# A change to a kernel

A Trainium2 kernel in raw Bass. Each change is traced through the code before it is run; then its result is given, and at the end why.

## The inputs

From the reference program:

~~~python
kernel_name = 'mk_xattn_ffn_d1_seqx_r2_4e2d91'
~~~

The reference program's inputs, by name, type and shape:

~~~text
x: float32 [8, 512, 2048]
ctx_4096: float32 [8, 512, 2048]
L0_xattn_Wt: float32 [512, 512]
L0_xattn_Wp: float32 [512, 512]
L0_xattn_Wg: float32 [512, 512]
L0_xattn_Wz: float32 [512, 64]
L0_xattn_gn_w: float32 [512]
L0_xattn_gn_b: float32 [512]
L0_ffn_up: float32 [16, 128, 512]
L0_ffn_down: float32 [16, 512, 128]
L0_ffn_perm: int32 [2048]
~~~

## The kernel

This version passes the check below. Parts that the changes do not touch are left out, as marked.

~~~python
from collections import Counter, defaultdict
from contextlib import ExitStack
import concourse.bass as bass
from concourse import mybir
F32 = mybir.dt.float32
F32R = mybir.dt.float32r
I32 = mybir.dt.int32
U32 = mybir.dt.uint32
ALU = mybir.AluOpType
ACT = mybir.ActivationFunctionType
AXIS = mybir.AxisListType
B = 8
C = 512
D = 2048
P = 128
NT = C // P
# ... lines 17 to 21 left out
NRAW = 3
NFB = 6
TURN = [(15.9, 19.0, 22.3, 25.5)] + [(13.5, 17.7, 22.8, 30.65)] + [(13.5, 17.7, 22.2, 27.8)] * 5
SBT = 5
# ... lines 26 to 31 stand in the diff
S_LOAD = (-13, -10, -7, -2.8, -1, 3.2, 4.8, 6.8)
YHEADS = {1: (8, 9), 2: (4, 5, 6, 7)}
S_FIRST = ((-5.9, -4.9, -3.9, -2.9), (-9.9, -7.9, -5.9, -3.9))
S_LATE = {4: 2.55, 5: 2.8, 6: 3.3, 7: 4.4}
def units(i):
# ... lines 37 to 40 left out
    half = [8 * (i % 2) + h for h in range(8)]
    if i == 2:
        half = half[6:] + half[:6]
    ws = [(h, [i - 2, i - 1]) for h in half]
    if i == B - 1:
        rest = [8 * ((i + 1) % 2) + h for h in range(8)]
# ... lines 47 to 53 stand in the diff
        self.at = {}
    def up(self, signal, *key, sem=None, by=1):
        sem = sem or signal
        assert (signal, *key) not in self.at, (signal, key)
        self.n[sem] += by
        self.at[(signal, *key)] = (sem, self.n[sem])
        return (sem, self.n[sem])
    def dma(self, signal, *key, sem=None, count=1):
        return self.up(signal, *key, sem=sem, by=16 * count)
def plan():
    n = Counts()
    at, order, free, slot = n.at, [], {}, {}
# ... lines 66 to 68 left out
    def put(t, stage, *a):
        tasks.append((t, len(tasks), stage, a))
    def take(*buffers):
        return [t for k in buffers for t in held.pop(k, [])]
    def give(token, *buffers):
        for k in buffers:
            held[k].append(token)
    def ring(what, size):
        k = nxt[what] % size
        nxt[what] += 1
        return k
    def banks(k):
        return ("PP", k, 0), ("PP", k, 1)
# ... lines 82 to 166 left out
        n.dma("sb", i, sem="sbt")
# ... lines 168 to 200 left out
        for ot in range(NT + 1):
            n.up("mvy", i, ot)
        order.append(("aggr_y", i))
    def load_wph(i):
        free["wphl", i] = take(("HX",))
        n.dma("wphl", i)
        order.append(("load_wph", i))
    def load_wpl(i):
        u = parts(i)[1]
        free["wpll", i] = take(("R", u, 0), ("R", u, 1))
        n.dma("wpll", i)
        order.append(("load_wpl", i))
# ... lines 213 to 223 stand in the diff
        if ot == blocks(i) - 1:
            u = parts(i)[1]
            give(t, ("HX",), ("R", 0, 0), ("R", 0, 1))
            give(t, *([("R", u, 0), ("R", u, 1)] if i else [("G", 0), ("G", 1)]))
        order.append(("v_mm", i, ot))
    def v_att(i, ot):
        if ot == 0:
            free["att", i] = take(("att",))
# ... lines 232 to 283 stand in the diff
    def g_bank(i):
        return (3, 1) if i == 0 else (1, 1)
    def g_mean_mm(i):
        free["gm", i] = take(("PP", *g_bank(i)))
        give(n.up("gmm", i, 0), ("att",), *([("half",)] if i >= LOCAL else []))
        order.append(("g_mean_mm", i))
    def g_mean(i):
# ... lines 291 to 293 left out
    def g_var_mm(i):
        n.up("gmm", i, 1)
        order.append(("g_var_mm", i))
    def g_var_a(i):
# ... lines 298 to 300 left out
    def g_root(i):
# ... lines 302 to 304 left out
    def g_var_b(i):
# ... lines 306 to 310 left out
    def mean_x1(i):
# ... lines 312 to 360 left out
    def xln2(i, ct, half=None):
# ... lines 362 to 385 left out
    def load_raw(h):
        sem = f"rh{h}" if h in YHEADS[1] + YHEADS[2] else f"rw{h % 2}"
# ... lines 388 to 487 left out
        for pr in range(2):
# ... lines 489 to 506 left out
    for pr in range(2):
        put(10.5 + 0.1 * pr, fold_hi, pr)
        put(10.7 + 0.1 * pr, fold_lo, pr)
    for k, h in enumerate((10, 11, 12, 13, 14, 15, 0, 1, 2, 3)):
        t = 17 + 1.8 * k
        put(t, load_raw, h)
# ... lines 513 to 519 stand in the diff
    kept = []
    for i in range(B):
        s0 = base[i]
        nb = blocks(i)
        local = i >= LOCAL
        y0, v0, f0 = s0 + 16, s0 + 32, s0 + 32 + nb
        first = i == 0
# ... lines 527 to 542 left out
        for q in range(NQ):
            for ct in range(NT):
                t = s0 + 6 + 2.1 * ct + 0.4 * q + (1.9 if ct == 3 else 0)
                t = 10.4 + 1.4 * ct + 0.22 * q if first else s0 + 11 + 2.1 * ct + 0.5 * q if i == 1 else t
                put(t, bn_x, i, ct, q)
        if first:
            for ct in range(NT):
                put(5.4 + 1.7 * ct, load_x, i, ct)
        put(y0 + 2.2 + late, aggr_x, i)
# ... lines 552 to 558 stand in the diff
        for q, t in enumerate((y0 - 1, y0 + 1.2, y0 + 2.6, y0 + 4.6)):
            for ct in range(NT):
                put(t + 0.25 * ct + late, row_c, i, q, ct)
                put(y0 - 1.5 + 2.4 * q + 0.5 * ct + 2 * late, add_c, i, q, ct)
        put(y0 + 5.8 + late, sum_c, i)
        put(y0 + 5.9 + late, store_sum, i)
        put(y0 + (7.1 if local else 7.6 + late), spread_sum, i)
        for c1 in range(NT):
# ... lines 567 to 588 stand in the diff
            for pr in range(2):
                t = y0 + 4 * q + 2 * pr + (3 if (i, q, pr) == (2, 3, 0) else 2)
# ... lines 591 to 593 left out
        if i:
            put(s0 + 12.5 if i > LOCAL else y0 + 1, load_wph, i)
            put(y0 + 12.1, load_wpl, i)
        for ot in range(nb):
# ... lines 598 to 618 stand in the diff
        put(e + 0.9, shift_x1, i)
        put(e + 1.8, turn_sd, i)
        put(e + 1.9, store_sd, i)
        put(f0 + 43 if last else f0 + 29.5 if i == 0 else e + 5, spread_sd, i)
        for ct in range(NT):
            for half in range(2 if last else 0):
                put(e + 1.1 + 1.5 * (4 * half + ct), xln2, i, ct, half)
# ... lines 626 to 677 left out
    for t, _, stage, a in sorted(tasks, key=lambda t: t[:2]):
# ... lines 679 to 682 left out
class Passed:
    def __init__(self, engine, sems):
        self.engine, self.sems, self.seen = engine, sems, {}
    def wait_ge(self, sem, value):
        if self.seen.get(sem, 0) < value:
            self.seen[sem] = value
            self.engine.wait_ge(self.sems[sem], value)
# ... lines 690 to 692 left out
def build_in(nc, ctx, x, cx, xT, cT, Wt, WpT, Wg, WpS, WgS, WzT, gnw, gnb, up, down, perm, outs):
    def sb(name, shape, dt=F32):
        return ctx.enter_context(nc.sbuf_tensor(name, shape, dt))
    def f32(ap):
        return ap.bitcast(F32)
    order, at, free, slot, total = plan()
    S = {name: ctx.enter_context(nc.semaphore("s_" + name)) for name in total}
    PP = [ctx.enter_context(nc.psum_tensor(f"PP{k}", [P, 2, 512], F32)) for k in range(4)]
# ... lines 701 to 703 left out
    HX = sb("HX", [P, 4, 512], F32R)
    RAW = [sb(f"RAW{k}", [P, 4, 512]) for k in range(NRAW)]
    WC = sb("WC", [P, 2, NT, C], F32R)
    WW = [sb(f"WW{k}", [P, 4, 512], F32R) for k in range(2)]
    GG = sb("GG", [P, 4, 512], F32R)
    G = [GG[:, 2 * k:2 * k + 2, :] for k in range(2)]
    FB = sb("FB", [P, NFB, 512])
    SMM = sb("SMM", [P, 4, 512])
    SM = [SMM[:, 2 * k:2 * k + 2, :].rearrange("p a n -> p (a n)").rearrange("p (r k c) -> p k r c", r=4, k=2)
# ... lines 713 to 721 stand in the diff
    half = sb("half", [P, 2, NT])
    bn1 = sb("bn1", [P, NT, NQ * 6])
# ... lines 724 to 730 left out
    rs = sb("rs", [P, 3, NT])
# ... lines 732 to 741 left out
    gm = sb("gm", [P, 2, NT])
    sm = sb("sm", [P, 6, NT])
# ... lines 744 to 750 stand in the diff
    def cols(k):
        return slice(k * W, (k + 1) * W)
    def part(k):
        return slice(k * P, (k + 1) * P)
    def raw_tile(h):
        name, k = slot["rw", h][0]
        return FB[:, k:k + 2, :] if name == "FB" else RAW[k][:, 2 * (h % 2):2 * (h % 2) + 2, :]
    def s_bank(c1):
        return PP[c1 // 2][:, c1 % 2, :]
# ... lines 760 to 764 left out
    def h_tile(f, p, lo):
        name, *k = slot["h", f, p]
        if name == "HX":
            return HX[:, 2 * lo:2 * lo + 2, :]
        return R[k[0]][:, 4 * k[1] + 2 * lo:4 * k[1] + 2 * lo + 2, :]
    def rows_of(f):
        return FB[:, slot["fb", f], :]
    def w_tile(w):
# ... lines 773 to 780 stand in the diff
        name, k = slot["tb", i, q][0]
        t = FB[:, 0:4, :] if name == "FB" else SMM[:] if name == "SM" else RAW[k][:]
# ... lines 783 to 789 left out
    def tensor(eng):
        pe = Passed(eng, S)
        for stage, *a in order:
# ... lines 793 to 833 left out
            elif stage == "v_mm":
# ... lines 835 to 837 left out
                pe.wait_ge(*(at["wphl", i] if i else at["wph",]))
                pe.wait_ge(*at["sevh", i, NT - 1])
                for j, l in enumerate((HX, wpl_unit(i))):
                    if j:
                        pe.wait_ge(*(at["wpll", i] if i else at["wpl",]))
                    for c1 in range(NT):
                        eng.matmul(s_bank(ot), l[:, c1, part(ot)], R[0][:, c1, :], start=(c1 == 0 and j == 0),
                                   stop=False)
                pe.wait_ge(*at["sevl", i, NT - 1])
                for c1 in range(NT):
                    t = eng.matmul(s_bank(ot), HX[:, c1, part(ot)], R[0][:, 4 + c1, :], start=False,
# ... lines 849 to 863 stand in the diff
                for t in free["gm", i]:
                    pe.wait_ge(*t)
                pe.wait_ge(*at["avg", 3])
                pe.wait_ge(*at["mvy", i, NT])
# ... lines 868 to 875 stand in the diff
                pe.wait_ge(*at["gst", i, "sum"])
                eng.matmul(g_bank(i)[:, 8:12], avg[:], sm[:, 2, :], start=True, stop=True).then_inc(S["gmm"], 1)
# ... lines 878 to 883 left out
                g, wt, pp = G[f % 2], w_tile(w), PP[slot["up", f, p]]
# ... lines 885 to 908 left out
    def scalar(eng):
        act = Passed(eng, S)
        for stage, *a in order:
            if stage == "fold_hi":
                pr = a[0]
# ... lines 914 to 929 stand in the diff
                eng.copy(HX[:], RAW[slot["wp"]][:]).then_inc(S["wph"], 1)
            elif stage == "s_hi":
# ... lines 932 to 936 left out
            elif stage == "y_hi":
# ... lines 938 to 941 left out
                eng.copy(R[slot["y", i, q]][:, 0:4, :], RAW[slot["c", i, q]][:]).then_inc(S["yhi"], 1)
            elif stage == "row_c":
# ... lines 944 to 950 left out
                eng.activation(FB[:, CJ, :], RAW[slot["c", i, q]][:, ct, :], ACT.Identity, scale=1.0,
                               accum_out=sxc[:, ct, q:q + 1]).then_inc(S["cs"], 1)
            elif stage == "y_ev":
# ... lines 954 to 957 left out
                eng.copy(Z[:, 2 * pr:2 * pr + 2, cols(q)], PP[2 + pr][:]).then_inc(S["yev"], 1)
            elif stage == "s_evh":
                i, c1 = a
                act.wait_ge(*at["sfix", i, c1])
                act.wait_ge(*at["rs1", i])
                if c1 == 0:
                    for t in free["sev", i]:
# ... lines 965 to 970 stand in the diff
                cs = slice(hf * 1024, (hf + 1) * 1024)
                act.wait_ge(*at["nm1", i, 1])
# ... lines 973 to 982 left out
                eng.activation(junk, Z[:, ct, cs], ACT.Square, bias=nm1[:, 1, ct:ct + 1], scale=1.0,
                               accum_out=sq[:, ct, hf:hf + 1]).then_inc(S["sq"], 1)
            elif stage == "xln2":
                i, ct, half = a
# ... lines 987 to 990 left out
                eng.activation(Z[:, ct, cs], Z[:, ct, cs], ACT.Identity, bias=nm2[:, ct:ct + 1],
                               scale=rs[:, 1, ct:ct + 1]).then_inc(S["xln2"], 1)
            elif stage == "g_hi":
# ... lines 994 to 997 left out
                eng.copy(G[f % 2][:, 0, :], rows_of(f)).then_inc(S["ghi"], 1)
# ... lines 999 to 1006 left out
    def vector(eng):
        dve = Passed(eng, S)
        for stage, *a in order:
            if stage == "constants":
                eng.memset(half[:, 0, :], -0.5).then_inc(S["half"], 1)
                eng.memset(half[:, 1, :], 0.5).then_inc(S["half"], 1)
# ... lines 1013 to 1016 left out
                eng.memset(every[:], 1.0 / 64).then_inc(S["avg"], 1)
                eng.memset(colc[:], 0.0).then_inc(S["zero"], 1)
# ... lines 1019 to 1026 stand in the diff
                eng.tensor_tensor(GG[:, 2:4, :], FB[:, 4:6, :], f32(HX[:, 2:4, :]),
                                  ALU.subtract).then_inc(S["abl"], 1)
            elif stage == "s_dot":
# ... lines 1030 to 1049 stand in the diff
                dve.wait_ge(*at["wch", pr])
                eng.tensor_tensor(WC[:, 1, 2 * pr:2 * pr + 2, :], PP[2 + pr][:],
                                  f32(WC[:, 0, 2 * pr:2 * pr + 2, :]), ALU.subtract).then_inc(S["wcl"], 1)
# ... lines 1053 to 1056 left out
            elif stage == "aggr_x":
# ... lines 1058 to 1066 left out
                eng.tensor_scalar(nmu[:], mv1[:, :, 0], -1.0, None, ALU.mult).then_inc(S["nmu"], 1)
# ... lines 1068 to 1078 left out
            elif stage == "add_c" and a[0] == 0:
# ... lines 1080 to 1082 left out
                eng.tensor_tensor(X[:, ct, cols(q)], X[:, ct, cols(q)], RAW[slot["c", i, q]][:, ct, :],
                                  ALU.add).then_inc(S["xc"], 1)
            elif stage == "sum_c":
# ... lines 1086 to 1093 left out
                eng.tensor_reduce(colc[:, 0:NT], sxc[:], AXIS.X, ALU.add).then_inc(S["sst"], 1)
# ... lines 1095 to 1098 left out
                eng.scalar_tensor_tensor(out=scol[:], in0=mv1[:, :, 0], scalar=float(D), in1=colc[:, 0:NT],
                                         op0=ALU.mult, op1=ALU.add).then_inc(S["sst"], 1)
            elif stage == "s_fix":
# ... lines 1102 to 1105 left out
                bank = s_bank(c1)
                eng.scalar_tensor_tensor(out=bank, in0=FB[:, SBT, :],
                                         scalar=nmu[:, c1:c1 + 1], in1=bank, op0=ALU.mult,
                                         op1=ALU.add).then_inc(S["sfix"], 1)
# ... lines 1110 to 1115 stand in the diff
            elif stage == "bn_y":
                i, q, ot = a
# ... lines 1118 to 1130 left out
            elif stage == "v_att":
                i, ot = a
                dve.wait_ge(*at["vmm", i, ot])
                dve.wait_ge(*at["wg", i])
# ... lines 1135 to 1141 stand in the diff
                i = a[0]
                gst = S["gst"]
                dve.wait_ge(*at["gmm", i, 0])
# ... lines 1145 to 1152 stand in the diff
                dve.wait_ge(*at["gst", i, "square"])
                eng.tensor_tensor(sm[:, 2, :], sm[:, 1, :], mvy[:, :, 1], ALU.add).then_inc(gst, 1)
                if i >= LOCAL:
                    dve.wait_ge(*at["gst", i, "high"])
                eng.tensor_scalar(sm[:, 3, :], gm[:, 0, :], 64.0, None, ALU.mult).then_inc(gst, 1)
            elif stage == "g_var_a":
                i = a[0]
                gst = S["gst"]
                dve.wait_ge(*at["gmm", i, 1])
                dve.wait_ge(*at["gst", i, "att"])
                eng.tensor_tensor(sm[:, 4, :], g_bank(i)[:, 8:12], sm[:, 3, :], ALU.mult).then_inc(gst, 1)
                dve.wait_ge(*at["gst", i, "va"])
                eng.tensor_tensor(sm[:, 4, :], sm[:, 4, :], sm[:, 3, :], ALU.mult).then_inc(gst, 1)
            elif stage == "g_var_b":
                i = a[0]
                gst = S["gst"]
                dve.wait_ge(*at["gpw", i, 1])
                eng.tensor_tensor(sm[:, 0, :], rs[:, 2, :], sm[:, 3, :], ALU.mult).then_inc(gst, 1)
                dve.wait_ge(*at["gst", i, "r"])
# ... lines 1172 to 1174 left out
                eng.tensor_tensor(sm[:, 5, :], sm[:, 0, :], gw[:], ALU.mult).then_inc(gst, 1)
                dve.wait_ge(*at["gst", i, "A"])
                eng.tensor_tensor(sm[:, 1, :], gm[:, 1, :], sm[:, 5, :], ALU.mult).then_inc(gst, 1)
                dve.wait_ge(*at["gst", i, "mA"])
# ... lines 1179 to 1181 left out
                eng.tensor_tensor(bc[:], gb[:], sm[:, 1, :], ALU.subtract).then_inc(gst, 1)
# ... lines 1183 to 1240 left out
                eng.tensor_tensor(h_tile(f, p, 1), PP[slot["up", f, p]][:], f32(h_tile(f, p, 0)),
                                  ALU.subtract).then_inc(S["hlo"], 1)
# ... lines 1243 to 1248 left out
    def gpsimd(eng):
        pool = Passed(eng, S)
        for stage, *a in order:
# ... lines 1252 to 1279 left out
            elif stage == "root_x":
# ... lines 1281 to 1287 left out
                eng.tensor_tensor(rs[:, 0, :], ve[:, 0, :], half[:, 0, :], ALU.pow).then_inc(S["rs1"], 1)
            elif stage == "root_x1":
                i = a[0]
                pool.wait_ge(*at["vr", i])
                eng.tensor_scalar(ve[:, 1, :], vr[:], 1.0 / D, EPS, ALU.mult, ALU.add).then_inc(S["rs2"], 1)
# ... lines 1293 to 1295 left out
                eng.tensor_tensor(rs[:, 1, :], ve[:, 1, :], half[:, 0, :], ALU.pow).then_inc(S["rs2"], 1)
# ... lines 1297 to 1299 left out
                eng.tensor_tensor(sd[:, 0, :], ve[:, 1, :], half[:, 1, :], ALU.pow).then_inc(S["rs2"], 1)
            elif stage == "g_root":
                i = a[0]
                pool.wait_ge(*at["gst", i, "vaa"])
                eng.tensor_scalar(ve[:, 2, :], sm[:, 4, :], EPS, None, ALU.add).then_inc(S["gpw"], 1)
                pool.wait_ge(*at["gpw", i, 0])
                eng.tensor_tensor(rs[:, 2, :], ve[:, 2, :], half[:, 0, :], ALU.pow).then_inc(S["gpw"], 1)
# ... lines 1307 to 1315 left out
            elif stage == "add_c" and a[0]:
                i, q, ct = a
                pool.wait_ge(*at["c", i, q])
                pool.wait_ge(*at["x", i, ct])
# ... lines 1320 to 1325 stand in the diff
                pool.wait_ge(*at["glo", f])
                pool.wait_ge(*at["sdmb", b])
                rows = rows_of(f).rearrange("p (r c) -> p r c", r=4)
                eng.tensor_tensor(rows, rows, SM[b % 2][:, 0],
                                  ALU.mult).then_inc(S["rmul"], 1)
                pool.wait_ge(*at["rmul", f])
                eng.tensor_tensor(rows, rows, SM[b % 2][:, 1],
                                  ALU.add).then_inc(S["radd"], 1)
# ... lines 1334 to 1338 left out
    def sync(eng):
        sp = Passed(eng, S)
        for stage, *a in order:
            if stage == "load_setup":
                eng.dma_start(Z[:, :, 0:C], Wt.rearrange("(t p) c -> p t c", p=P)).then_inc(S["wt"], 16)
                sp.wait_ge(*at["bd0",])
# ... lines 1345 to 1350 left out
            elif stage == "load_wp":
                for t in free["wp"]:
                    sp.wait_ge(*t)
                eng.dma_start(RAW[slot["wp"]][:], WpT.rearrange("(t p) o -> p t o", p=P)).then_inc(
# ... lines 1355 to 1360 left out
            elif stage == "load_s":
                i, j = a
                k = slot["s", i, j]
                for t in free["s", i, j]:
                    sp.wait_ge(*t)
                rows = slice(256 * j, 256 * (j + 1))
                if (i, j) == (0, 0):
                    for t, sem in enumerate((S["sfirst"], S[f"raw{k}"])):
                        for e, src in enumerate((xT, cT)):
                            eng.dma_start(RAW[k][:, 2 * e + t, :],
                                          src[i, rows, :].rearrange("(p t) c -> p t c", t=2)[:, t, :]).then_inc(sem, 16)
                    continue
                eng.dma_start(RAW[k][:, 0:2, :], xT[i, rows, :].rearrange("(p t) c -> p t c", t=2)).then_inc(
                    S[f"raw{k}"], 16)
                eng.dma_start(RAW[k][:, 2:4, :], cT[i, rows, :].rearrange("(p t) c -> p t c", t=2)).then_inc(
                    S[f"raw{k}"], 16)
            elif stage == "load_x":
                i, ct = a
                for t in free["x", i, ct]:
                    sp.wait_ge(*t)
                eng.dma_start(X[:, ct, :], x[i, part(ct), :]).then_inc(S[f"xin{ct}"], 16)
            elif stage == "load_c":
                i, q = a
                k = slot["c", i, q]
                for t in free["c", i, q]:
                    sp.wait_ge(*t)
                eng.dma_start(RAW[k][:], cx[i, :, cols(q)].rearrange("(t p) d -> p t d", p=P)).then_inc(
                    S[f"raw{k}"], 16)
            elif stage == "store_x":
                i, q = a
                sp.wait_ge(*at["tr", i, q, NT - 1])
                for r in range(4):
                    eng.dma_start(xg_rows(i, q, r), tb_part(i, q, r)).then_inc(S[f"xg{q}"], 16)
            elif stage == "load_wg":
# ... lines 1395 to 1416 stand in the diff
                for t in free["m", i, g]:
                    sp.wait_ge(*t)
                for pr in range(2):
                    sp.wait_ge(*at["mst", g, pr])
                eng.dma_start(RAW[k][:], m_d[g]).then_inc(S[f"raw{k}"], 16)
            elif stage == "load_wph":
                for t in free["wphl", a[0]]:
                    sp.wait_ge(*t)
                sp.wait_ge(*at["wpk",])
                nc1 = blocks(a[0]) * P
                eng.dma_start(f32(HX[:, :, 0:nc1]), wp_d[:, 0:4, 0:nc1]).then_inc(S["wphl"], 16)
            elif stage == "load_wpl":
                for t in free["wpll", a[0]]:
                    sp.wait_ge(*t)
                sp.wait_ge(*at["wpk",])
                nc1 = blocks(a[0]) * P
                eng.dma_start(f32(wpl_unit(a[0])[:, 0:4, 0:nc1]), wp_d[:, 4:8, 0:nc1]).then_inc(S["wpll"], 16)
            elif stage == "load_w":
                w, h, j = a
                for t in free["w", w, j]:
                    sp.wait_ge(*t)
                sp.wait_ge(*at["wk", h])
                eng.dma_start(f32(w_tile(w)[:, 2 * j:2 * j + 2, :]), w_d[h, :, 2 * j:2 * j + 2, :]).then_inc(
                    S[f"w{w if w in (2, 3) else w % 2}{j}"], 16)
            elif stage == "store_sum":
                i = a[0]
                sp.wait_ge(*at["sst", i, "row"])
# ... lines 1444 to 1446 left out
            elif stage == "spread_sum":
                i = a[0]
                sp.wait_ge(*at["vs", i])
                for t in free["sb", i]:
                    sp.wait_ge(*t)
                eng.dma_start(FB[:, SBT, :], vs_d[i].partition_broadcast(P)).then_inc(S["sbt"], 16)
            elif stage == "store_sd":
                i = a[0]
                sp.wait_ge(*at["tsd", i])
# ... lines 1456 to 1458 left out
            elif stage == "spread_sd":
                i = a[0]
                sp.wait_ge(*at["vq", i])
                for t in free["sm", i]:
                    sp.wait_ge(*t)
# ... lines 1464 to 1476 left out
def kernel(x, ctx_4096, L0_xattn_Wt, L0_xattn_Wp, L0_xattn_Wg, L0_xattn_Wz, L0_xattn_gn_w, L0_xattn_gn_b,
           L0_ffn_up, L0_ffn_down, L0_ffn_perm):
    import numpy as np
# ... lines 1480 to 1486 stand in the diff
        "Wt": L0_xattn_Wt, "WpT": np.asarray(L0_xattn_Wp).T, "Wg": L0_xattn_Wg,
        "WpS": twice(L0_xattn_Wp), "WgS": twice(L0_xattn_Wg),
        "WzT": np.asarray(L0_xattn_Wz).reshape(8, 64, 64).transpose(0, 2, 1),
# ... lines 1490 to 1496 stand in the diff
        arrays["in_" + name] = a
        args.append(nc.dram_tensor("in_" + name, a.shape, mybir.dt.from_np(a.dtype), kind="ExternalInput").ap())
    args.append([nc.dram_tensor(f"out_{b}", (2048, 512), F32, kind="ExternalOutput").ap() for b in range(8)])
    build(nc, *args)
    r = run_bass_kernel_spmd(nc, [arrays], core_ids=[0])
    out = np.stack([r.results[0][f"out_{b}"] for b in range(8)])
    out = out.reshape(8, 2048, 4, 4, 32).transpose(0, 3, 2, 4, 1)
    return np.ascontiguousarray(out.reshape(8, 512, 2048))
~~~

## The check

Each version is built for the chip and then run in the instruction-level simulator with its race detector on. The run must end, and the outputs must be finite and agree with the reference within bounds. A version can fail by a data race, a semaphore race, a deadlock, NaN or inf, wrong values, a read of memory that it has not written, or a refusal by the build. The simulator fills memory that was never written with NaN and refuses most reads of bytes that still belong to an earlier tile.

## Change 1, to the kernel above

~~~diff
--- before.py
+++ after.py
@@ -26,6 +26,8 @@
 CJ = 4
 UPS = (0, 2, 3)
 LOCAL = 3
+GP = (0, 1)
+GD = (2, 3)
 STAGE = {(0, 0): (0, 1), (0, 1): (2, 3), (1, 0): (4, 5), (1, 1): (0, 1)}
 S_EARLY = ([(-1 + 0.2 * dt, 0.5 + 0.2 * dt) for dt in range(4)],
            [(2.0, 2.5), (2.25, 2.75), (3.0, 3.25), (3.5, 3.75)])
@@ -47,7 +49,7 @@
         ws = ws[:1] + [(h, [i - 1]) for h in rest] + ws[1:] + [(h, [i]) for h in range(ND)]
     return ws
 def blocks(i):
-    return NT - 1 if i >= LOCAL else NT
+    return NT - 2 if i >= LOCAL else NT
 class Counts:
     def __init__(self):
         self.n = Counter()
@@ -213,11 +215,16 @@
     def load_wg(i):
         if i == 0:
             n.dma("wg", 0, sem="wg0")
-        else:
-            k = slot["wg", i] = slot["c", i, 3] if i < 3 else ring("raw", NRAW)
+        elif i < LOCAL:
+            k = slot["wg", i] = slot["c", i, 3]
             free["wg", i] = take(("raw", k))
             n.dma("wg", i, sem=f"raw{k}")
+        else:
+            n.dma("wg", i, sem="wgl")
         order.append(("load_wg", i))
+    def keep_wg():
+        n.dma("wgk", count=2)
+        order.append(("keep_wg",))
     def v_mm(i, ot):
         free["v", i, ot] = take(("PP", ot // 2, ot % 2))
         t = n.up("vmm", i, ot)
@@ -232,52 +239,72 @@
         t = n.up("att", i, ot)
         give(t, ("PP", ot // 2, ot % 2))
         if ot == blocks(i) - 1:
-            give(t, *([("raw", slot["wg", i])] if i else [("SM", 0), ("SM", 1)]))
+            give(t, *([("HX",)] if i >= LOCAL else [("raw", slot["wg", i])] if i else [("SM", 0), ("SM", 1)]))
         order.append(("v_att", i, ot))
-    def load_ab():
-        free["ab"] = take(*[("FB", k) for k in range(2, 6)])
-        n.dma("ab", count=2)
-        order.append(("load_ab",))
-    def ab_hi():
-        free["abh"] = take(("HX",))
-        n.up("abh")
-        order.append(("ab_hi",))
-    def ab_lo():
-        free["abl"] = take(("G", 0), ("G", 1))
+    def load_ab(r):
+        free["ab", r] = take(*[("FB", k) for k in range(2, 6)])
+        n.dma("ab", r, count=2)
+        order.append(("load_ab", r))
+    def ab_hi(r):
+        free["abh", r] = take(("HX",))
+        n.up("abh", r)
+        order.append(("ab_hi", r))
+    def ab_lo(r):
+        free["abl", r] = take(("G", 0), ("G", 1))
         for k in range(2):
-            t = n.up("abl", k)
+            t = n.up("abl", r, k)
         give(t, *[("FB", k) for k in range(2, 6)])
-        order.append(("ab_lo",))
-    def m_mm(g):
-        free["mm", g] = take(*banks(2), *banks(3))
-        t = n.up("mmm", g)
-        if g:
+        order.append(("ab_lo", r))
+    def m_mm(r, e):
+        free["mm", r, e] = take(*banks(2), *banks(3))
+        t = n.up("mmm", r, e)
+        if e:
             give(t, ("HX",), ("G", 0), ("G", 1))
-        order.append(("m_mm", g))
-    def m_ev(g, pr):
-        free["mst", g, pr] = take(*[("FB", k) for k in STAGE[g, pr]])
-        give(n.up("mev", g, pr), *banks(2 + pr))
-        order.append(("m_ev", g, pr))
-    def store_m(g, pr):
-        give(n.dma("mst", g, pr, sem=f"mst{g}{pr}"), *[("FB", k) for k in STAGE[g, pr]])
-        order.append(("store_m", g, pr))
+        order.append(("m_mm", r, e))
+    def m_ev(r, e, pr):
+        free["mst", r, e, pr] = take(*[("FB", k) for k in STAGE[e, pr]])
+        give(n.up("mev", r, e, pr), *banks(2 + pr))
+        order.append(("m_ev", r, e, pr))
+    def store_m(r, e, pr):
+        give(n.dma("mst", 2 * r + e, pr, sem=f"mst{e}{pr}"), *[("FB", k) for k in STAGE[e, pr]])
+        order.append(("store_m", r, e, pr))
     def load_m(i, g):
         k = slot["m", i, g] = ring("raw", NRAW)
         free["m", i, g] = take(("raw", k))
         n.dma("m", i, g, sem=f"raw{k}")
         order.append(("load_m", i, g))
     def s_dot(i, c1, g):
-        if (c1, g) == (0, 0):
+        if (c1, g) == (0, GD[0]):
             free["dot", i] = take(("dot",))
         t = n.up("dot", i, c1, g)
-        if g:
+        if g == GD[-1]:
             give(t, ("PP", c1 // 2, c1 % 2))
         if c1 == NT - 1:
             give(t, ("raw", slot["m", i, g]))
         order.append(("s_dot", i, c1, g))
+    def sums_free(i):
+        if ("half", i) not in free:
+            free["half", i] = take(("half",))
+    def s_cp(i, c1):
+        if c1 == 0:
+            free["sf", i] = take(("SF",))
+        t = n.up("scp", i, c1)
+        give(t, ("PP", c1 // 2, c1 % 2))
+        if c1 == NT - 1:
+            give(t, ("rs1",))
+        order.append(("s_cp", i, c1))
+    def s_mul(i, g, c1):
+        t = n.up("smul", i, g, c1)
+        if (g, c1) == (GP[-1], NT - 1):
+            give(t, ("SF",))
+        order.append(("s_mul", i, g, c1))
+    def s_acc(i, g):
+        sums_free(i)
+        give(n.up("sacc", i, g), ("raw", slot["m", i, g]))
+        order.append(("s_acc", i, g))
     def dot_sum(i):
-        free["half", i] = take(("half",))
-        for g in range(2):
+        sums_free(i)
+        for g in GD:
             t = n.up("dsum", i, g)
         give(t, ("dot",), ("rs1",))
         order.append(("dot_sum", i))
@@ -513,7 +540,7 @@
         put(t + 3.3, w_hi, h)
         put(t + 3.4, w_lo, h)
         put(t + 3.5, keep_w, h)
-    base = [0, 36, 88] + [156 + 67 * k for k in range(B - 3)]
+    base = [0, 36, 88] + [156 + 66 * k for k in range(B - 3)]
     f = 0
     w = 0
     w_used = {}
@@ -552,7 +579,7 @@
         put(y0 + (2.3 + late if i else 8), root_x, i)
         for q, t in enumerate((s0 + 9, s0 + 11, s0 + 13, y0 + 1.5 + late)):
             put(t, load_c, i, q)
-        put(y0 + (12.4 if 0 < i < 3 else 4.2), load_wg, i)
+        put(s0 + 12.6 if i > LOCAL else y0 + 1.1 if local else y0 + (12.4 if i else 4.2), load_wg, i)
         for q, t in enumerate((y0 - 3, y0 + 0.4, y0 + 4.3, y0 + 8.3)):
             put(t, y_hi, i, q)
             put(t + 0.2, y_lo, i, q)
@@ -567,22 +594,33 @@
             put(y0 + 10.0 + 0.55 * c1 if local else y0 + 11.3 + (0.6 if i < 2 else 0) + 0.6 * c1, s_fix, i, c1)
             put(y0 + 10.25 + 0.55 * c1 if local else y0 + 11.5 + (0.6 if i < 2 else 0) + 0.6 * c1, s_evh, i, c1)
             put(y0 + 10.9 + 0.55 * c1 if local else y0 + 12.2 + (0.6 if i < 2 else 0) + 0.6 * c1, s_evl, i, c1)
-            for g in range(2 if local else 0):
-                put(y0 + (13.0, 14.2, 15.3, 16.6)[c1] + 0.1 * g, s_dot, i, c1, g)
+            if local:
+                put(y0 + 10.3 + 0.55 * c1, s_cp, i, c1)
+                for g in GD:
+                    put(y0 + (13.0, 14.2, 15.3, 16.6)[c1] + 0.1 * (g - GD[0]), s_dot, i, c1, g)
+                put(y0 + 11.4 + 0.55 * c1, s_mul, i, GP[0], c1)
+                put(f0 + 0.3 + 0.7 * c1, s_mul, i, GP[1], c1)
         if local:
             put(y0 + 17.2, dot_sum, i)
-            put(y0 + 6.2, load_m, i, 0)
-            put(y0 + 9.0, load_m, i, 1)
-        if i == LOCAL:
-            put(s0 + 1.2, load_ab)
-            put(s0 + 4.0, ab_hi)
-            put(s0 + 4.3, ab_lo)
-            for g in range(2):
-                put(s0 + 8.4 + 1.2 * g, m_mm, g)
+            put(y0 + 14.6, s_acc, i, GP[0])
+            put(f0 + 3.4, s_acc, i, GP[1])
+            put(y0 + 4.4, load_m, i, GD[0])
+            put(y0 + 6.2, load_m, i, GP[0])
+            put(y0 + 9.0, load_m, i, GD[1])
+            put(y0 + 16.7, load_m, i, GP[1])
+        if i == 2:
+            put(s0 + 1, keep_wg)
+        if i in (LOCAL - 1, LOCAL):
+            r = i - (LOCAL - 1)
+            put(s0 + 1.2, load_ab, r)
+            put(s0 + 4.0, ab_hi, r)
+            put(s0 + 4.3, ab_lo, r)
+            for e in range(2):
+                put(s0 + 8.4 + 1.2 * e, m_mm, r, e)
                 for pr in range(2):
-                    t = s0 + 8.8 + 1.2 * (g + pr * g) + 0.05 * pr
-                    put(t, m_ev, g, pr)
-                    put(t + 0.4, store_m, g, pr)
+                    t = s0 + 8.8 + 1.2 * (e + pr * e) + 0.05 * pr
+                    put(t, m_ev, r, e, pr)
+                    put(t + 0.4, store_m, r, e, pr)
         for q in range(NQ):
             for ot in range(NT):
                 put(y0 + 4 * q + ot, y_mm, i, q, ot)
@@ -598,21 +636,22 @@
             put(v0 + ot + (0.5 if i and ot == nb - 1 else 0), v_mm, i, ot)
             put(v0 + ot + ((1.4 if i else 0.5) if ot == nb - 1 else 0.95), v_att, i, ot)
         put(v0 + nb - 0.6, aggr_y, i)
-        put(f0 + 1.2, g_mean_mm, i)
-        put(f0 + 1.25, g_mean, i)
-        put(f0 + 2.3, g_var_mm, i)
-        put(f0 + 2.35, g_var_a, i)
-        put(f0 + 2.4, g_root, i)
-        put(f0 + (3.9 if first else 5.25), g_var_b, i)
+        gs0 = f0 + (3.9 if local else 0)
+        put(gs0 + 1.2, g_mean_mm, i)
+        put(gs0 + 1.25, g_mean, i)
+        put(gs0 + (2.5 if local else 2.3), g_var_mm, i)
+        put(gs0 + (2.55 if local else 2.35), g_var_a, i)
+        put(gs0 + (2.6 if local else 2.4), g_root, i)
+        put(gs0 + (3.4 if local else 3.9 if first else 5.25), g_var_b, i)
         last = i == B - 1
         for k in range(8):
             ct, hf = k // 2, k % 2
-            t = f0 + 5 + 0.8 * k if first else f0 + 3.25 + 2 * (k + 2) if last else base[i + 1] - 0.3 + 0.95 * k
+            t = f0 + 5 + 0.8 * k if first else f0 + 7.45 + 2 * k if last else base[i + 1] - 0.3 + 0.95 * k
             put(t, x1_piece, i, ct, hf)
             put(t + (1.2 if last else 0.9), square_x1, i, ct, hf)
             if hf and not last:
                 put(t + 0.1, load_x, i + 1, ct)
-        put(f0 + (4.1 if first else 5.26), mean_x1, i)
+        put(gs0 + (3.45 if local else 4.1 if first else 5.26), mean_x1, i)
         e = f0 + 12 if first else f0 + 22.8 if last else base[i + 1] + 8.6
         put(e, sum_sq, i)
         put(e + 0.1, root_x1, i)
@@ -713,9 +752,10 @@
           for k in range(2)]
     avg = sb("avg", [P, P])
     every = sb("every", [P, P])
-    dot = sb("dot", [P, 2, NT])
-    dotj = sb("dotj", [P, 2, NT])
-    ag = sb("ag", [P, 2])
+    SF = sb("SF", [P, NT, C])
+    dot = sb("dot", [P, len(GD), NT])
+    dotj = sb("dotj", [P, len(GD), NT])
+    ag = sb("ag", [P, 4])
     perm_sb = sb("perm_sb", [P, ND], I32)
     gw = sb("gw", [P, NT])
     gb = sb("gb", [P, NT])
@@ -744,7 +784,8 @@
     bc = sb("bc", [P, NT])
     xg_d = [nc.dram_tensor(f"xg_scratch{b}", [D, C], F32, kind="Internal") for b in range(B)]
     w_d = nc.dram_tensor("w_scratch", [ND, P, 4, 512], F32, kind="Internal")
-    m_d = nc.dram_tensor("m_scratch", [2, P, NT, C], F32, kind="Internal")
+    m_d = nc.dram_tensor("m_scratch", [4, P, NT, C], F32, kind="Internal")
+    wg_d = nc.dram_tensor("wg_scratch", [P, 4, 256], F32, kind="Internal")
     wp_d = nc.dram_tensor("wp_scratch", [P, 8, 512], F32, kind="Internal")
     vs_d = nc.dram_tensor("vs_scratch", [B, C], F32, kind="Internal")
     vq_d = nc.dram_tensor("vq_scratch", [B, 4, 2, P], F32, kind="Internal")
@@ -773,8 +814,10 @@
         return R[2][:, 4 * (w - 2):4 * (w - 2) + 4, :] if w in (2, 3) else WW[w % 2]
     def wpl_unit(i):
         return R[2 if i % 2 else 1] if i else GG
-    def wg_tile(i):
-        return RAW[slot["wg", i]] if i else SMM
+    def wg_tile(i, ot):
+        if i >= LOCAL:
+            return f32(HX[:, 2 * ot:2 * ot + 2, 256:512])
+        return (RAW[slot["wg", i]] if i else SMM)[:, ot, :].rearrange("p (s o) -> p s o", s=2)
     def g_bank(i):
         return PP[3][:, 1, :] if i == 0 else PP[1][:, 1, :]
     def tb_tile(i, q):
@@ -849,15 +892,15 @@
                                    stop=(c1 == NT - 1))
                 t.then_inc(S["vmm"], 1)
             elif stage == "m_mm":
-                g = a[0]
-                for t in free["mm", g]:
+                r, e = a
+                for t in free["mm", r, e]:
                     pe.wait_ge(*t)
-                pe.wait_ge(*at["abh",])
-                pe.wait_ge(*at["abl", 1])
+                pe.wait_ge(*at["abh", r])
+                pe.wait_ge(*at["abl", r, 1])
                 for c1 in range(NT):
                     bank = PP[2 + c1 // 2][:, c1 % 2, :]
-                    eng.matmul(bank, HX[:, g, part(c1)], HX[:, 2 + g, :], start=True, stop=False)
-                    t = eng.matmul(bank, HX[:, g, part(c1)], GG[:, 2 + g, :], start=False, stop=True)
+                    eng.matmul(bank, HX[:, e, part(c1)], HX[:, 2 + e, :], start=True, stop=False)
+                    t = eng.matmul(bank, HX[:, e, part(c1)], GG[:, 2 + e, :], start=False, stop=True)
                 t.then_inc(S["mmm"], 1)
             elif stage == "g_mean_mm":
                 i = a[0]
@@ -868,8 +911,9 @@
                 pe.wait_ge(*at["att", i, blocks(i) - 1])
                 t = eng.matmul(g_bank(i)[:, 0:8], avg[:], am[:].rearrange("p a b -> p (a b)"), start=True, stop=True)
                 if i >= LOCAL:
-                    pe.wait_ge(*at["dsum", i, 1])
-                    t = eng.matmul(g_bank(i)[:, 12:14], every[:], ag[:], start=True, stop=True)
+                    pe.wait_ge(*at["dsum", i, GD[-1]])
+                    pe.wait_ge(*at["sacc", i, GP[-1]])
+                    t = eng.matmul(g_bank(i)[:, 12:16], every[:], ag[:], start=True, stop=True)
                 t.then_inc(S["gmm"], 1)
             elif stage == "g_var_mm":
                 i = a[0]
@@ -914,16 +958,17 @@
                 act.wait_ge(*at["wc", pr])
                 eng.copy(WC[:, 0, 2 * pr:2 * pr + 2, :], PP[2 + pr][:]).then_inc(S["wch"], 1)
             elif stage == "ab_hi":
-                act.wait_ge(*at["ab",])
-                for t in free["abh"]:
+                r = a[0]
+                act.wait_ge(*at["ab", r])
+                for t in free["abh", r]:
                     act.wait_ge(*t)
                 eng.copy(HX[:], FB[:, 2:6, :]).then_inc(S["abh"], 1)
             elif stage == "m_ev":
-                g, pr = a
-                act.wait_ge(*at["mmm", g])
-                for t in free["mst", g, pr]:
+                r, e, pr = a
+                act.wait_ge(*at["mmm", r, e])
+                for t in free["mst", r, e, pr]:
                     act.wait_ge(*t)
-                k = STAGE[g, pr][0]
+                k = STAGE[e, pr][0]
                 eng.copy(FB[:, k:k + 2, :], PP[2 + pr][:]).then_inc(S["mev"], 1)
             elif stage == "wp_hi":
                 act.wait_ge(*at["wp",])
@@ -965,6 +1010,21 @@
                         act.wait_ge(*t)
                 eng.activation(R[0][:, c1, :], s_bank(c1), ACT.Identity,
                                scale=rs[:, 0, c1:c1 + 1]).then_inc(S["sevh"], 1)
+            elif stage == "s_cp":
+                i, c1 = a
+                act.wait_ge(*at["sfix", i, c1])
+                act.wait_ge(*at["rs1", i])
+                if c1 == 0:
+                    for t in free["sf", i]:
+                        act.wait_ge(*t)
+                eng.activation(SF[:, c1, :], s_bank(c1), ACT.Identity, scale=rs[:, 0, c1:c1 + 1]).then_inc(S["scp"], 1)
+            elif stage == "s_acc":
+                i, g = a
+                act.wait_ge(*at["smul", i, g, NT - 1])
+                for t in free["half", i]:
+                    act.wait_ge(*t)
+                m = RAW[slot["m", i, g]][:].rearrange("p a n -> p (a n)")
+                eng.activation(m, m, ACT.Identity, scale=1.0, accum_out=ag[:, g:g + 1]).then_inc(S["sacc"], 1)
             elif stage == "square_x1":
                 i, ct, hf = a
                 k = 2 * ct + hf
@@ -1019,8 +1079,9 @@
                 eng.memset(cold[:], 0.0).then_inc(S["zero"], 1)
                 eng.memset(Z[:, 0, 1024:1536], 0.0).then_inc(S["bd0"], 1)
             elif stage == "ab_lo":
-                dve.wait_ge(*at["abh",])
-                for t in free["abl"]:
+                r = a[0]
+                dve.wait_ge(*at["abh", r])
+                for t in free["abl", r]:
                     dve.wait_ge(*t)
                 eng.tensor_tensor(HX[64:128, 0:2, :], FB[64:128, 2:4, :], f32(HX[64:128, 0:2, :]),
                                   ALU.subtract).then_inc(S["abl"], 1)
@@ -1030,20 +1091,20 @@
                 i, c1, g = a
                 dve.wait_ge(*at["sfix", i, c1])
                 dve.wait_ge(*at["m", i, g])
-                if (c1, g) == (0, 0):
+                if (c1, g) == (0, GD[0]):
                     for t in free["dot", i]:
                         dve.wait_ge(*t)
-                m = RAW[slot["m", i, g]][:, c1, :]
+                m, k = RAW[slot["m", i, g]][:, c1, :], g - GD[0]
                 eng.tensor_tensor_reduce(out=m, in0=s_bank(c1), in1=m, scale=1.0, scalar=0.0, op0=ALU.mult,
-                                         op1=ALU.add, accum_out=dot[:, g, c1:c1 + 1]).then_inc(S["dot"], 1)
+                                         op1=ALU.add, accum_out=dot[:, k, c1:c1 + 1]).then_inc(S["dot"], 1)
             elif stage == "dot_sum":
                 i = a[0]
-                dve.wait_ge(*at["dot", i, NT - 1, 1])
+                dve.wait_ge(*at["dot", i, NT - 1, GD[-1]])
                 dve.wait_ge(*at["rs1", i])
                 for t in free["half", i]:
                     dve.wait_ge(*t)
-                for g in range(2):
-                    eng.tensor_tensor_reduce(out=dotj[:, g, :], in0=dot[:, g, :], in1=rs[:, 0, :], scale=1.0, scalar=0.0,
+                for k, g in enumerate(GD):
+                    eng.tensor_tensor_reduce(out=dotj[:, k, :], in0=dot[:, k, :], in1=rs[:, 0, :], scale=1.0, scalar=0.0,
                                              op0=ALU.mult, op1=ALU.add, accum_out=ag[:, g:g + 1]).then_inc(S["dsum"], 1)
             elif stage == "fold_lo":
                 pr = a[0]
@@ -1110,6 +1171,8 @@
             elif stage == "s_evl":
                 i, c1 = a
                 dve.wait_ge(*at["sevh", i, c1])
+                if i >= LOCAL:
+                    dve.wait_ge(*at["scp", i, c1])
                 eng.scalar_tensor_tensor(out=R[0][:, 4 + c1, :], in0=s_bank(c1), scalar=rs[:, 0, c1:c1 + 1],
                                          in1=f32(R[0][:, c1, :]), op0=ALU.mult,
                                          op1=ALU.subtract).then_inc(S["sevl"], 1)
@@ -1135,7 +1198,8 @@
                 if ot == 0:
                     for t in free["att", i]:
                         dve.wait_ge(*t)
-                eng.tensor_tensor_reduce(out=s_bank(ot), in0=s_bank(ot), in1=wg_tile(i)[:, ot, :], scale=1.0,
+                bank = s_bank(ot).rearrange("p (s o) -> p s o", s=2)
+                eng.tensor_tensor_reduce(out=bank, in0=bank, in1=wg_tile(i, ot), scale=1.0,
                                          scalar=0.0, op0=ALU.mult, op1=ALU.add,
                                          accum_out=am[:, 0, ot:ot + 1]).then_inc(S["att"], 1)
             elif stage == "g_mean":
@@ -1145,8 +1209,8 @@
                 eng.tensor_copy(gm[:].rearrange("p a b -> p (a b)"), g_bank(i)[:, 0:8]).then_inc(gst, 1)
                 dve.wait_ge(*at["gst", i, "gm"])
                 if i >= LOCAL:
-                    eng.tensor_copy(gm[0:64, 0, 3:4], g_bank(i)[0:64, 12:13]).then_inc(gst, 1)
-                    eng.tensor_copy(gm[64:128, 0, 3:4], g_bank(i)[64:128, 13:14]).then_inc(gst, 1)
+                    eng.tensor_copy(gm[0:64, 0, 2:4], g_bank(i)[0:64, 12:16:2]).then_inc(gst, 1)
+                    eng.tensor_copy(gm[64:128, 0, 2:4], g_bank(i)[64:128, 13:16:2]).then_inc(gst, 1)
                 eng.tensor_tensor(sm[:, 0, :], am[:, 1, :], gm[:, 1, :], ALU.subtract).then_inc(gst, 1)
                 dve.wait_ge(*at["gst", i, "diff"])
                 eng.tensor_tensor(sm[:, 1, :], sm[:, 0, :], sm[:, 0, :], ALU.mult).then_inc(gst, 1)
@@ -1320,6 +1384,12 @@
                 pool.wait_ge(*at["bn1", i, ct, NQ - 1])
                 eng.tensor_tensor(X[:, ct, cols(q)], X[:, ct, cols(q)], RAW[slot["c", i, q]][:, ct, :],
                                   ALU.add).then_inc(S["xc"], 1)
+            elif stage == "s_mul":
+                i, g, c1 = a
+                pool.wait_ge(*at["m", i, g])
+                pool.wait_ge(*at["scp", i, c1])
+                m = RAW[slot["m", i, g]][:, c1, :]
+                eng.tensor_tensor(m, m, SF[:, c1, :], ALU.mult).then_inc(S["smul"], 1)
             elif stage == "resid":
                 f, b = a
                 pool.wait_ge(*at["ghi", f])
@@ -1395,22 +1465,31 @@
                 if a[0] == 0:
                     eng.dma_start(SMM[:], Wg.rearrange("(t p) o -> p t o", p=P)).then_inc(S["wg0"], 16)
                     continue
+                if a[0] >= LOCAL:
+                    sp.wait_ge(*at["wgk",])
+                    for t in free["wphl", a[0]]:
+                        sp.wait_ge(*t)
+                    eng.dma_start(f32(HX[:, :, 256:512]), wg_d[:, :, :]).then_inc(S["wgl"], 16)
+                    continue
                 k = slot["wg", a[0]]
                 for t in free["wg", a[0]]:
                     sp.wait_ge(*t)
-                nb = blocks(a[0])
-                eng.dma_start(RAW[k][:, 0:nb, :], Wg[0:nb * P, :].rearrange("(t p) o -> p t o", p=P)).then_inc(
-                    S[f"raw{k}"], 16)
+                eng.dma_start(RAW[k][:], Wg.rearrange("(t p) o -> p t o", p=P)).then_inc(S[f"raw{k}"], 16)
+            elif stage == "keep_wg":
+                for t in range(2):
+                    eng.dma_start(wg_d[:, 2 * t:2 * t + 2, :],
+                                  Wg[t * P:(t + 1) * P, :].rearrange("p (s o) -> p s o", s=2)).then_inc(S["wgk"], 16)
             elif stage == "load_ab":
-                for t in free["ab"]:
+                r = a[0]
+                for t in free["ab", r]:
                     sp.wait_ge(*t)
-                eng.dma_start(FB[:, 2:4, :], WpS).then_inc(S["ab"], 16)
-                eng.dma_start(FB[:, 4:6, :], WgS).then_inc(S["ab"], 16)
+                eng.dma_start(FB[:, 2:4, :], WpS[:, 2 * r:2 * r + 2, :]).then_inc(S["ab"], 16)
+                eng.dma_start(FB[:, 4:6, :], WgS[:, 2 * r:2 * r + 2, :]).then_inc(S["ab"], 16)
             elif stage == "store_m":
-                g, pr = a
-                sp.wait_ge(*at["mev", g, pr])
-                k = STAGE[g, pr][0]
-                eng.dma_start(m_d[g, :, 2 * pr:2 * pr + 2, :], FB[:, k:k + 2, :]).then_inc(S[f"mst{g}{pr}"], 16)
+                r, e, pr = a
+                sp.wait_ge(*at["mev", r, e, pr])
+                k = STAGE[e, pr][0]
+                eng.dma_start(m_d[2 * r + e, :, 2 * pr:2 * pr + 2, :], FB[:, k:k + 2, :]).then_inc(S[f"mst{e}{pr}"], 16)
             elif stage == "load_m":
                 i, g = a
                 k = slot["m", i, g]
@@ -1480,7 +1559,7 @@
     import concourse.bacc as bacc
     from concourse.bass_utils import run_bass_kernel_spmd
     def twice(w):
-        w = np.asarray(w)[384:512].reshape(2, 64, 512)
+        w = np.asarray(w)[256:512].reshape(4, 64, 512)
         return np.concatenate([w, w], axis=1).transpose(1, 0, 2)
     ins = {
         "x": x, "cx": ctx_4096, "xT": np.asarray(x).transpose(0, 2, 1), "cT": np.asarray(ctx_4096).transpose(0, 2, 1),
@@ -1490,7 +1569,7 @@
         "gnw": np.asarray(L0_xattn_gn_w).reshape(4, 128).T, "gnb": np.asarray(L0_xattn_gn_b).reshape(4, 128).T,
         "up": L0_ffn_up, "down": L0_ffn_down, "perm": np.asarray(L0_ffn_perm).reshape(16, 128).T,
     }
-    nc = bacc.Bacc("TRN2", target_bir_lowering=False, num_devices=1)
+    nc = bacc.Bacc("TRN2", target_bir_lowering=False, num_devices=1, dynamic_dma_scratch_size=8192)
     arrays, args = {}, []
     for name, a in ins.items():
         a = np.ascontiguousarray(a)
~~~

### Trace

1. Hunks in order.
- `GP = (0, 1)`, `GD = (2, 3)`; `blocks(i)` is 2 for i >= 3.
- Plan: `load_wg` for local i uses sem `wgl`; new `keep_wg` (`wgk`); `v_att` gives `("HX",)`; ab/m stages take a round r; new `s_cp`, `s_mul`, `s_acc`, `sums_free`, tag `("SF",)`.
- Schedule: base step 66; four `load_m` per local i; r = 0 at i = 2, r = 1 at i = 3; g stages later by 3.9.
- Buffers: `SF` [128,4,512], `ag` [128,4], `m_d` 4 groups, `wg_d` [128,4,256]; `wg_tile(i, ot)` in `HX[:, :, 256:512]`.
- PE: `m_mm` by (r, e); `g_bank[:, 12:16]` waits `dsum`, `sacc`.
- ACT: `s_cp` reads `s_bank(c1)`, writes `SF`; `s_acc` writes `ag[:, g]`.
- DVE: `s_dot` index k; `s_evl` waits `scp`; `v_att` 3-D view; `gm[:, 0, 2:4]`.
- Pool: `s_mul`. SP: `keep_wg`, Wg into HX, sliced `WpS`/`WgS`. Host: `twice` rows 256:512; scratch 8192.

2. Space. `SF` adds 4·512·4 = 8192 bytes per partition, `ag` 8 more. The Trainium skill, "SBUF — State Buffer", gives a 16 KiB descriptor scratch; `dynamic_dma_scratch_size=8192` returns 8192. The net is about 8 bytes. The `R`, `Z`, `X` allocations are left out, so no total can be formed.

3. Numerics. Group g is rows 256+64g. `load_ab` r loads groups 2r, 2r+1; `store_m` writes `m_d[2r+e]`. `ag[:, 0:2]` = sum of m·S·rs via `SF`; `ag[:, 2:4]` via `dot`, `rs`. Columns 12..15 hold groups 0..3. Partitions 0:64 take 12, 14 (blocks 2, 3 low halves = groups 0, 2); 64:128 take 13, 15 (groups 1, 3). `wg_d[p, 2t+s, o] = Wg[128t+p, 256s+o]`, and `HX[:, 2ot:2ot+2, 256:512]` matches the bank view `s=2`. The indices agree.

4. HX sharing for local i. `load_wph` writes columns 0:256 (`nc1 = 2·128`), `v_mm` reads `part(ot)`, ot < 2, so 0:256. `load_wg` writes 256:512 after the tokens of `free["wphl", i]`; it is planned at s0+12.6 after s0+12.5, and at y0+1.1 after y0+1. `v_att` waits `at["wg", i]` and gives `("HX",)` back. For i = 3, `m_mm(1,1)` at s0+9.6 gives HX before `load_wph` at s0+17 takes it. Ordered.

5. `keep_wg` at 89 writes two disjoint slices of `wg_d`, `wgk` reaches 32, and `load_wg` waits `at["wgk",]` = 32. Nothing else writes `wg_d`.

6. ab round at i = 2 (s0 = 88). `load_ab(0)` at 89.2, `ab_hi` 92, `m_mm` 96.4 and 97.6. The second round on sem `ab` (32 → 64) waits the `abl` and `mst` tokens of FB 2..5 unless a stage in between took them; the FB, G and HX users around i = 2 are left out. `mst{e}{pr}` goes 16 then 32, with `m_ev` taking the staging slots each round. `load_m` waits `at["mst", g, pr]` for g = 0..3, all set by 167.2+0.45, ahead of y0+4.4 = 176.4.

7. RAW ring, i = 3 (y0 = 172, f0 = 190). Takes in order: c0, c1, c2, c3, m2, m0, m3, m1. With c0 in slot a: c3 = a, m2 = a+1, m0 = a+2, m3 = a, m1 = a+1. c1 readers: `y_hi` y0+0.4, `y_lo` y0+0.6, `row_c` y0+1.2..1.95, `add_c` y0+0.9..2.4, before m2 at y0+4.4 (`late` is defined in left-out lines). m1 at y0+16.7 takes a+1 after `s_dot(3,3,2)` at y0+16.6 gave it. m0's slot is given by `s_acc` at y0+14.6, m1's at f0+3.4. Three ring takes per i stay 8+4 against the old 8+4−… count: old c0..c3, wg, m0, m1 = 7, new 8; the next i's `load_s` times come from left-out code.

8. `SF`. `s_cp(i,0)` waits `free["sf", i]`, given by `s_mul(i,1,3)`, the last of eight Pool reads on counter `smul`. `s_mul` waits `at["scp", i, c1]` and `at["m", i, g]`; `s_acc` waits `smul` of c1 = 3. `ag` writers share `free["half", i]`, first taken by `s_acc(i,0)` at y0+14.6; columns are disjoint between ACT and DVE. `s_mul` has only SBUF operands, legal on Pool.

9. PSUM banks `s_bank(c1)`. ACT reads in `s_evh` and `s_cp`; `s_evl` waits both. `s_dot` waits `sfix` and `m` but not `scp`, yet follows `s_evl(i,c1)` on DVE (y0+10.9.. against y0+13..), whose wait on `scp` holds the queue; the Trainium skill, "PSUM — Partial Sum Buffer", states that ACT and DVE queues are strict FIFO. `v_mm` takes bank 0 at y0+16 after `s_dot(i,0,3)` gave it at y0+13.1. `s_cp(i,3)` and `s_dot(i,3,3)` give their tokens to (1,1) for its next taker. Bank (1,0), formerly released by `v_att` ot = 2, now holds the `s_cp`, `s_dot` tokens for the next taker.

10. Deadlock? `g_mean_mm` at f0+5.1 waits `sacc(i,1)` (f0+3.4) ← `smul` (f0+2.4) ← `load_m` (y0+16.7) ← `s_dot` (y0+16.6). Every wait in this chain points to an earlier plan time, so it forms no cycle.

11. `am[:, 0, 2]`. `g_mean_mm` reads all of `am`; column 2 is now unwritten for i >= 3, but `v_att(0..2, 2)` wrote it earlier. The value is stale and finite, and `gm[:, 0, 2:4]` overwrites the result after `at["gst", i, "gm"]`. The `gst` count is unchanged: two copies before and after.

12. Lost ordering? `m_mm` for r = 0 runs within i = 2, which later uses banks 2, 3 and `G` too; it takes `banks(2), banks(3)` and `m_ev` gives them back. `g_var_b` for local moves from f0+5.25 to f0+7.3, `mean_x1` to f0+7.35, and the last `x1_piece` starts f0+7.45, still after. For i = 3..6, `x1_piece` sits at base[i+1]−0.3 = s0+65.7, far later. The FFN stages near f0 that take HX or `h_tile` are left out; a take of `("HX",)` between `v_mm` (v0+1.5) and `v_att` (v0+2.4 > f0 = v0+2) would miss the new `v_att` token. With nb = 2, `v_att(i,1)` is planned at f0+0.4, so an HX writer planned in f0−0.5..f0+0.4 would overwrite columns 256:512 unordered. The times of those writers are not printed.

13. `rs[:, 0, :]`. `s_cp` reads it after `at["rs1", i]` and gives `("rs1",)` at c1 = 3, beside `dot_sum`'s token, so `root_x(i+1)` waits both. `s_acc` reads and writes `m` in place over 2048 elements, with the next load waiting `sacc`.

14. Weighing. No printed line shows a certain fault. Possible ones, in order met: SBUF overflow at build (step 2, offset by the scratch cut), a wrong-order take at the i = 2 ab round or the RAW ring (steps 6, 7), an HX overwrite (step 12). The riskiest new access is `v_att` reading `HX[:, 2ot:2ot+2, 256:512]`, closed by `dve.wait_ge(*at["wg", i])` and the `("HX",)` give. The forecast is a pass.

Verdict before the run: it passes the check (chance of passing: 57 in 100).

### Result

The version passed the check. It also gave the right result on a Trainium2 chip.

## Why change 1 passed

A near version failed with a data race:

~~~text
PsumBankConflict: PSUM bank conflict (core 0): DVE READ(PP0) and the earlier Activation READ(PP0) both use PSUM bank 0, partitions 0-31, and nothing orders them: the earlier instruction is Activation instruction #356 and engine DVE is only synchronized with Activation instructions through #355.
Prior Instruction I-10842 : ACT Activation out=[dt.float32@SF_set:[[2048, 128], [1, 512]]] in=[dt.float32@PP0_set:[[1024, 128], [1, 512]], 0, dt.float32@rs_set:[[12, 128], [1, 1]], 0] func=ActivationFunctionType.Identity  update:S[s_scp]++1
[cut]
~~~

From that version to this one:

~~~diff
--- before.py
+++ after.py
@@ -1172,4 +1172,6 @@
                 i, c1 = a
                 dve.wait_ge(*at["sevh", i, c1])
+                if i >= LOCAL:
+                    dve.wait_ge(*at["scp", i, c1])
                 eng.scalar_tensor_tensor(out=R[0][:, 4 + c1, :], in0=s_bank(c1), scalar=rs[:, 0, c1:c1 + 1],
                                          in1=f32(R[0][:, c1, :]), op0=ALU.mult,
~~~

The tightest place is the set of PSUM banks `s_bank(c1)`. For i >= 3 the change adds a second ScalarE reader, `s_cp`, planned at y0+10.3+0.55·c1, just behind `s_evh` at y0+10.25+0.55·c1. VectorE reads the same bank in `s_evl` at y0+10.9+0.55·c1. Before the change `s_evh` was the only printed ScalarE reader of `s_bank(c1)`, and `dve.wait_ge(*at["sevh", i, c1])` covered it; that wait says nothing of the later `s_cp`.

The Trainium skill, "PSUM — Partial Sum Buffer", gives the rule: two engines may not be on one bank and quadrant at once, two reads included, and colliding readers mostly get wrong data. The message applies the same rule.

The line that keeps the change right is `dve.wait_ge(*at["scp", i, c1])` in `s_evl`. The near version lacks only that wait. Its message names I-10842, an Activation from `PP0` into `SF` that updates `s_scp`: `s_cp` on bank 0, c1 = 0. VectorE was synchronized through #355, likely `s_evh`, one short of #356. The VectorE instruction is cut from the message; it is likely `s_evl`. `s_dot` has no `scp` wait of its own and is covered by standing behind `s_evl` on the VectorE queue. The near version on a chip: not run.

The trace in hindsight. Step 9 decided it: "`s_evl` waits both", with `s_dot` behind that wait. Step 14 named the `v_att` read of `HX` as riskiest; the near run shows the PSUM read pair was the spot that broke.

Step 7 holds one false phrase, "Three ring takes per i stay": the listed takes rise from 7 to 8, as its own recount says. Step 8 has a wrong index: the token that `s_cp(i,0)` waits for in `free["sf", i]` comes from `s_mul(i-1,1,3)`, the last read of the previous i. Step 1's "g stages later by 3.9" holds only for `g_mean_mm` and `g_mean`; measured from f0, `g_var_mm`, `g_var_a` and `g_root` move by 4.1 and `g_var_b` by 2.05.

Step 2 guessed the default of `dynamic_dma_scratch_size`; steps 6, 7 and 12 rested on left-out lines; step 10 said "Every wait" after following one chain. The run settles these for this version: the build found space, the run ended, and no race appeared on `HX`, `FB` or `RAW`.

To carry over. When a change adds a ScalarE read of a PSUM bank that VectorE also reads, check that the VectorE access is ordered against the new read, for example by its own wait on that read's semaphore or by such a wait ahead of it on the VectorE queue, since a wait on an earlier ScalarE instruction does not cover a later one and two reads collide too.
